# A change to a kernel

A Trainium2 kernel in Tile. Each change is traced through the code before it is run; then its result is given, and at the end why.

## The inputs

From the reference program:

~~~python
kernel_name = 'mk_adj_resnorm_d4_adj_256_372c4f'
~~~

The reference program's inputs, by name, type and shape:

~~~text
x: float32 [4096, 256]
adj: int32 [4096, 4096]
L0_gnn_positions: float32 [4096, 3]
L0_gnn_curv_feats: float32 [4096, 6]
L0_gnn_W: float32 [256, 256]
L0_gnn_a_l: float32 [8, 32]
L0_gnn_a_r: float32 [8, 32]
L0_gnn_Wc: float32 [8, 6]
L0_gnn_gate: float32 []
L1_gnn_W_fc: float32 [256, 256]
L1_gnn_b_fc: float32 [256]
L1_gnn_w_att: float32 [512]
L1_gnn_b_att: float32 []
L2_gnn_W: float32 [4, 256, 64]
L2_gnn_a1: float32 [4, 64]
L2_gnn_a2: float32 [4, 64]
L2_gnn_Wr: float32 [256, 256]
L2_gnn_br: float32 [256]
L2_gnn_gamma: float32 [256]
L2_gnn_beta: float32 [256]
L3_gnn_W0: float32 [256, 256]
L3_gnn_W1: float32 [256, 256]
L3_gnn_a1: float32 [512, 1]
L3_gnn_W2: float32 [256, 256]
L3_gnn_a2: float32 [512, 1]
L3_gnn_W3: float32 [256, 256]
L3_gnn_a3: float32 [512, 1]
~~~

## The kernel

This version passes the check below. Parts that the changes do not touch are left out, as marked.

~~~python
from contextlib import ExitStack
import concourse.bass as bass
import concourse.tile as tile
from concourse import mybir
from concourse._compat import with_exitstack
from concourse.masks import make_identity
F32 = mybir.dt.float32
F32R = mybir.dt.float32r
BF16 = mybir.dt.bfloat16
U8 = mybir.dt.uint8
I32 = mybir.dt.int32
AF = mybir.ActivationFunctionType
ALU = mybir.AluOpType
AX = mybir.AxisListType
PSUM = bass.MemoryType.PSUM
DRAM = bass.MemoryType.DRAM
P = 128
IC = 512
# ... lines 19 to 24 stand in the diff
    N = out.shape[0]
    NT = N // P
    NIC = N // IC
    ITS = IC // P
    ctx.enter_context(nc.allow_non_contiguous_dma(reason="small parameters and replicated rows"))
    const = ctx.enter_context(tc.tile_pool(name="const", bufs=1))
    carry = ctx.enter_context(tc.tile_pool(name="carry", bufs=2))
    epi = ctx.enter_context(tc.tile_pool(name="epi", bufs=2))
    dram = ctx.enter_context(tc.tile_pool(name="dram", bufs=1, space=DRAM))
    ident = const.tile([P, P], F32, name="ident")
    make_identity(nc, ident)
    ones = const.tile([P, P], F32, name="ones")
    nc.vector.memset(ones, 1.0)
# ... lines 38 to 43 stand in the diff
            self.w, self.wt, self.scores, self.pre = w, wt, scores, pre
            self.f2 = carry.tile([P, NT, nh], F32, name=f"{name}_f2", tag="f2")
            self.xs = carry.tile([P, 2, NT], F32, name=f"{name}_xs", tag="xs")
            self.cs = carry.tile([P, nh, C // nh + 1], F32, name=f"{name}_cs", tag="cs")
        def prepare(self, st, ps):
            self.ps = ps
            nh, nf = self.nh, self.nf
            wp = st.enter_context(tc.tile_pool(name=f"{self.name}_w", bufs=1))
            self.xp = st.enter_context(tc.tile_pool(name=f"{self.name}_x", bufs=2))
            wx = wp.tile([P, 2, C + nf], F32, name="wx")
# ... lines 54 to 65 left out
            if self.pre is not None:
                pre = wp.tile([P, 2, C], F32, name="pre")
                nc.gpsimd.dma_start(pre, self.pre.rearrange("(k p) o -> p k o", p=P))
                both = wp.tile([P, 2, C + nf], F32, name="both")
                for mt in range(2):
                    pw = ps([P, C + nf], "pw")
                    for kt in range(2):
                        nc.tensor.matmul(pw, pre[:, kt, mt * P:(mt + 1) * P], wx[:, kt, :], start=kt == 0, stop=kt == 1)
# ... lines 74 to 82 stand in the diff
                bcol = wp.tile([P, 2, 1], F32, name="bcol")
                nc.gpsimd.dma_start(bcol, self.bias.rearrange("(k p o) -> p k o", p=P, o=1))
                wide = wp.tile([P, 2, P], F32, name="bwide")
                nc.vector.tensor_copy(wide, bcol.to_broadcast([P, 2, P]))
                pb = ps([P, nf], "pb")
                for kt in range(2):
# ... lines 89 to 93 left out
        def rows(self, T, x):
            nh, ps = self.nh, self.ps
            pt = ps([P, 2, P], "xT_p")
            xT = self.xp.tile([P, 2, P], F32, name="xT")
# ... lines 98 to 102 left out
            for kt in range(2):
                nc.tensor.matmul(ph, xT[:, kt, :], self.wx[:, kt, 0:C + nh], start=kt == 0, stop=kt == 1)
            ph_h = ph[:, 0:C].rearrange("p (h d) -> p h d", h=nh)
            if self.bias is None:
                nc.any.tensor_copy(self.V(T), ph_h)
                nc.vector.tensor_copy(self.f2[:, T, :], ph[:, C:])
            else:
# ... lines 110 to 120 stand in the diff
                    nc.tensor.matmul(pr, xT[:, kt, :], self.wr[:, kt, :], start=kt == 0, stop=kt == 1)
                self.extra[1](T, pr)
        def sums(self):
            nh = self.nh
            total = self.xp.tile([P, 2, 1], F32, name="total")
            nc.vector.tensor_reduce(total, self.xs, AX.X, ALU.add)
            wide = self.xp.tile([P, 2, P], F32, name="total_w", bufs=1)
            nc.vector.tensor_copy(wide, total.to_broadcast([P, 2, P]))
            pc = self.ps([P, C], "pc")
# ... lines 130 to 138 left out
    def extremes(pool, ps, f2, nh, more=None):
        hl = pool.tile([P, 2 if more is None else 3, nh], F32, name="hl")
        by_head = f2.rearrange("p t h -> p h t")
        nc.vector.tensor_reduce(hl[:, 0, :], by_head, AX.X, ALU.max)
        nc.vector.tensor_reduce(hl[:, 1, :], by_head, AX.X, ALU.min)
        nc.vector.tensor_scalar_mul(hl[:, 1, :], hl[:, 1, :], -1.0)
        if more is not None:
            nc.vector.tensor_reduce(hl[:, 2, :], more.rearrange("p t h -> p h t"), AX.X, ALU.max)
        k = hl.shape[1] * nh
        pt = ps([k, P], "spread_p")
        nc.tensor.transpose(pt, hl.rearrange("p a h -> p (a h)"), ident)
        best = pool.tile([k, 1], F32, name="spread_b")
        nc.vector.tensor_reduce(best, pt, AX.X, ALU.max)
        wide = pool.tile([k, P], F32, name="spread_w")
        nc.vector.tensor_copy(wide, best.to_broadcast([k, P]))
        pb = ps([P, k], "spread_q")
        nc.tensor.transpose(pb, wide, ident[0:k, 0:k])
        res = pool.tile([P, hl.shape[1], nh], F32, name="spread_r")
        nc.vector.tensor_copy(res.rearrange("p a h -> p (a h)"), pb)
        return hl, res
    def shifts(pool, high, neg_low, s, name):
        shape = list(high.shape)
        neg_M = pool.tile(shape, F32, name=f"{name}_neg_M")
        nc.vector.tensor_scalar_mul(neg_M, high, -1.0)
        v_shift = pool.tile(shape, F32, name=f"{name}_v_shift")
        nc.vector.tensor_scalar_mul(v_shift, high, -0.75)
        nc.vector.scalar_tensor_tensor(v_shift, neg_low, 0.25, v_shift, ALU.mult, ALU.add)
        sc = pool.tile(shape, F32, name=f"{name}_sc")
        nc.vector.tensor_sub(sc, high, neg_low)
        nc.vector.tensor_scalar_mul(sc, sc, 0.5 * s)
        return neg_M, v_shift, sc
    def row_factors(pool, ps, hl, fT, s, r_d, width, name):
        nh = fT.shape[0]
        ends = pool.tile([nh, 2], F32, name="ends")
        for k in range(2):
            pt = ps([nh, P], "ends_p")
            nc.tensor.transpose(pt, hl[:, k, :], ident)
            nc.vector.tensor_reduce(ends[:, k:k + 1], pt, AX.X, ALU.max)
        neg_M, _, sc = shifts(pool, ends[:, 0:1], ends[:, 1:2], s, name)
        for i in range(0, N, width):
            f = fT[:, i:i + width]
            nc.vector.tensor_scalar(f, f, neg_M, ends[:, 1:2], ALU.max, ALU.min)
            nc.scalar.activation(f, f, AF.Exp, bias=sc, scale=s)
            nc.sync.dma_start(r_d[:, i:i + width], f)
    def moments(y, mv):
        st = epi.tile([P, nc.vector.BN_STATS_DIM], F32, name="bn_st")
# ... lines 185 to 197 left out
    def quotients(num, den, cs, nh, it):
        d = C // nh
        emp = epi.tile([P, 1], F32, name="emp")
        nc.vector.tensor_scalar(emp, den[:, 0, :], 0.0, None, ALU.is_equal)
        fixed = epi.tile([P, nh, d + 1], F32, name="fixed")
        nc.vector.scalar_tensor_tensor(fixed[:, :, 0:d], cs[:, :, 0:d], emp, num, ALU.mult, ALU.add)
        nc.vector.scalar_tensor_tensor(fixed[:, :, d:], cs[:, :, d:], emp, den, ALU.mult, ALU.add)
        rden = epi.tile([P, nh, 1], F32, name="rden")
        nc.vector.reciprocal(rden, fixed[:, :, d:])
        y = epi.tile([P, C], F32, name=f"y{it}", bufs=1)
        nc.vector.tensor_tensor(y.rearrange("p (h d) -> p h d", h=nh), fixed[:, :, 0:d],
                                rden.to_broadcast([P, nh, d]), ALU.mult)
        return y
    def residual_norm(ys, res, dst, i0):
        mv = epi.tile([P, len(ys), 2], F32, name="mv")
        for it, y in enumerate(ys):
            xr = epi.tile([P, C], F32, name="xr")
            nc.sync.dma_start(xr, res[i0 + it * P:i0 + (it + 1) * P, :])
            nc.gpsimd.tensor_add(y, y, xr)
            moments(y, mv[:, it, :])
        rs = epi.tile([P, len(ys)], F32, name="rs")
        inv_std(mv, rs)
# ... lines 220 to 283 stand in the diff
                nc.gpsimd.dma_start(gate, a["L0_gate"][0].partition_broadcast(CF))
                nc.vector.tensor_scalar_mul(wc, wc, gate)
                rep = cp.tile([CF, L, CF], F32, name="rep")
# ... lines 287 to 294 stand in the diff
                nc.vector.tensor_scalar_mul(wcol, pw, 2.0)
                delta = cp.tile([KF, L], F32, name="delta")
# ... lines 297 to 337 stand in the diff
                    proj.rows(T, xt)
                proj.sums()
                f2, csb = proj.f2, proj.cs
# ... lines 341 to 438 stand in the diff
        m = pool.tile([P, nk, TG, IC], U8, name="mask")
# ... lines 440 to 451 stand in the diff
        return [quotients(t[:, 0:C].unsqueeze(1), t[:, C:C + 1].unsqueeze(1), cs, 1, it) for it, t in enumerate(acc)]
    def vector_scores(pairs):
        return [(kt, 0, P, col, vec[kt * P:(kt + 1) * P, :]) for col, vec in pairs for kt in range(2)]
    s2 = dram.tile([N, C], F32, name="s2")
    s3 = dram.tile([N, C], F32, name="s3")
    V1_d = dram.tile([NT, P, C], F32, name="V1_d")
    with ExitStack() as st:
        xp = st.enter_context(tc.tile_pool(name="l1_px", bufs=4))
# ... lines 460 to 467 left out
        for T in range(NT):
# ... lines 469 to 473 left out
    va = ctx.enter_context(tc.tile_pool(name="va", bufs=1))
    H2, D2 = 4, C // 4
    def layer1(proj, nxt):
        with ExitStack() as st:
# ... lines 478 to 488 left out
                V = work.tile([P, C + 2], F32, name="V")
# ... lines 490 to 494 left out
            for ic in range(NIC):
# ... lines 496 to 507 left out
                ys = wide_quotients(acc, proj.cs)
# ... lines 509 to 514 left out
    nc.gpsimd.dma_start(gamma, a["L2_gamma"].partition_broadcast(P))
    beta = vp.tile([P, C], F32, name="beta")
    nc.gpsimd.dma_start(beta, a["L2_beta"].partition_broadcast(P))
    br = vp.tile([P, C], F32, name="br")
    nc.gpsimd.dma_start(br, a["L2_br"].partition_broadcast(P))
    def residual(T, pr):
# ... lines 521 to 527 stand in the diff
            lp = st.enter_context(tc.tile_pool(name="l2", bufs=1))
            two = st.enter_context(tc.tile_pool(name="l2_two", bufs=2))
            work = st.enter_context(tc.tile_pool(name="l2_work", bufs=3))
            pool = st.enter_context(tc.tile_pool(name="l2_ps", bufs=1, space=PSUM))
            ps = tags(pool, ["pa", "pb"])
# ... lines 533 to 539 stand in the diff
                nc.scalar.activation(v[:, :, h], proj.f2[:, :, h], AF.Exp, bias=v_shift[:, h:h + 1])
                nc.scalar.activation(t_[:, :, h], proj.f2[:, :, h], AF.Exp, bias=sc[:, h:h + 1], scale=-s)
            for T in range(NT):
                nc.vector.tensor_tensor(V[:, T], V[:, T], v[:, T, :].unsqueeze(2).to_broadcast([P, H2, D2 + 1]),
                                        ALU.mult)
            num = [[pool.tile([P, IC], F32, name=f"num{q}{k}") for k in range(nk)] for q in range(H2 // 2)]
# ... lines 546 to 548 left out
            for ic in range(NIC // nk):
                i0 = ic * W
                R = two.tile([P, H2, nk, IC], F32, name="R")
                nc.sync.dma_start(R.rearrange("p h k i -> p h (k i)"), r_d[:, i0:i0 + W].partition_broadcast(P))
                for T in range(NT):
                    if T % TG == 0:
# ... lines 555 to 561 stand in the diff
                    for q in range(H2 // 2):
                        for k in range(nk):
                            for e in range(2):
                                nc.tensor.matmul(num[q][k][e * D2:(e + 1) * D2, :], V[:, T, 2 * q + e, 0:D2],
                                                 ws[2 * q + e][:, k], **edge)
# ... lines 567 to 571 left out
                sbs = []
                for k in range(nk):
                    sb = lp.tile([P, H2 // 2 + 1, IC], F32, name=f"sb{k}")
# ... lines 575 to 577 left out
                for k in range(nk):
                    j0 = i0 + k * IC
                    ys = []
                    for it in range(ITS):
                        pt = ps([P, H2 // 2 + 1, P], "pt")
# ... lines 583 to 589 left out
                        r = epi.tile([P, C], F32, name="xr")
# ... lines 591 to 594 left out
                    inv_std(mv, rs)
                    for it, y in enumerate(ys):
                        normed(y, y, mv[:, it, :], rs[:, it:it + 1])
                        nc.gpsimd.tensor_mul(y, y, gamma)
                        nc.gpsimd.tensor_add(y, y, beta)
# ... lines 600 to 606 stand in the diff
            two = st.enter_context(tc.tile_pool(name=f"l3_{n}_two", bufs=2))
            work = st.enter_context(tc.tile_pool(name=f"l3_{n}_work", bufs=4))
            pool = st.enter_context(tc.tile_pool(name=f"l3_{n}_ps", bufs=1, space=PSUM))
            ps = tags(pool, ["pa", "pb"])
            _, fs = extremes(lp, ps, proj.f2, 1)
            neg_M, v_shift, sc = shifts(lp, fs[:, 0, :], fs[:, 1, :], s, f"l3_{n}")
            v = lp.tile([P, NT], F32, name="v")
            t_ = lp.tile([P, NT], F32, name="t_")
            nc.scalar.activation(v, proj.f2[:, :, 0], AF.Exp, bias=v_shift)
            nc.scalar.activation(t_, proj.f2[:, :, 0], AF.Exp, bias=sc, scale=-s)
# ... lines 617 to 623 stand in the diff
                    if ic == 0:
                        nc.vector.tensor_scalar_mul(V[:, T], V[:, T], v[:, T:T + 1])
                    if T % TG == 0:
                        m = masks(work, ic, 1, T)
                    w = work.tile([P, IC], F32, name="w")
# ... lines 629 to 634 left out
                ys = wide_quotients(acc, proj.cs)
# ... lines 636 to 641 left out
            if nxt is not None:
                nxt.sums()
    scores = []
    for h in range(H2):
        kt, p0 = divmod(h * D2, P)
        scores.append((kt, p0, D2, h, a["L2_a1"][h:h + 1, :].rearrange("o d -> d o")))
# ... lines 648 to 657 stand in the diff
        V = pool.tile([P, NT, C + 1], F32, name=f"V3_{n}", tag="V")
# ... lines 659 to 673 stand in the diff
    from concourse.bass_utils import run_bass_kernel_spmd
    g = {k: np.asarray(v) for k, v in inputs.items()}
    w2 = g["L2_gnn_W"].transpose(1, 0, 2).reshape(C, C)
    arrays = {
        "x": g["x"],
# ... lines 679 to 717 left out
~~~

## The check

Each version is built for the chip and then run in the instruction-level simulator with its race detector on. The run must end, and the outputs must be finite and agree with the reference within bounds. A version can fail by a data race, a semaphore race, a deadlock, NaN or inf, wrong values, a read of memory that it has not written, or a refusal by the build. The simulator fills memory that was never written with NaN and refuses most reads of bytes that still belong to an earlier tile. Tile gives a tile its slot at its first write; tiles of one tag take their slots in the order in which the code first writes them, while other ready work may be reordered; a deadlock over slots is found when the kernel is built.

## Change 1, to the kernel above

~~~diff
--- before.py
+++ after.py
@@ -19,6 +19,8 @@
 C = 256
 EPS = 1e-5
 NOT_EDGE = -1e30
+SLOT_TILES = [29, 21, 18, 17, 15, 15, 14, 13, 13, 12, 12, 11, 11, 11, 10, 10,
+              10, 10, 10, 9, 9, 9, 9, 9, 9, 9, 8, 8, 8, 8, 8, 8]
 @with_exitstack
 def gnn_stack(ctx: ExitStack, tc: tile.TileContext, a: dict, out: bass.AP):
     nc = tc.nc
@@ -38,6 +40,12 @@
     eps = const.tile([P, 1], F32, name="eps")
     nc.vector.memset(eps, EPS)
     mask_d = dram.tile([NIC, P, NT, IC], U8, name="mask_d")
+    def tags(pool, names):
+        count = [0]
+        def ps(shape, name):
+            count[0] += 1
+            return pool.tile(shape, F32, name=name, tag=names[count[0] % len(names)])
+        return ps
     class Projection:
         def __init__(self, name, nh, scores, nf, w, wt, V=None, f1=None, bias=None, pre=None, extra=None):
             self.name, self.nh, self.nf, self.V, self.f1, self.bias, self.extra = name, nh, nf, V, f1, bias, extra
@@ -74,9 +82,6 @@
                     nc.vector.tensor_copy(both[:, mt, :], pw)
                 wx = both
             self.wx = wx
-            if self.f1 == "wide":
-                self.w1 = wp.tile([P, 2, P], F32, name="w1")
-                nc.vector.tensor_copy(self.w1, wx[:, :, C + nh:C + nh + 1].to_broadcast([P, 2, P]))
             if self.bias is not None:
                 self.bx = wp.tile([P, C + nh], F32, name="bx")
                 nc.gpsimd.dma_start(self.bx[:, 0:C], self.bias.partition_broadcast(P))
@@ -110,11 +115,10 @@
                 nc.vector.tensor_add(self.V(T), ph_h, self.bx[:, 0:C].rearrange("p (h d) -> p h d", h=nh))
                 nc.vector.tensor_add(self.f2[:, T, :], ph[:, C:], self.bx[:, C:])
             if self.f1 is not None:
-                rows, lhs = (P, self.w1) if self.f1 == "wide" else (nh, self.wx[:, :, C + nh:])
-                pf = ps([rows, P], "pf")
+                pf = ps([nh, P], "pf")
                 for kt in range(2):
-                    nc.tensor.matmul(pf, lhs[:, kt, :], xT[:, kt, :], start=kt == 0, stop=kt == 1)
-                nc.vector.tensor_copy(self.F1[:, T * P:(T + 1) * P], pf)
+                    nc.tensor.matmul(pf, self.wx[:, kt, C + nh:], xT[:, kt, :], start=kt == 0, stop=kt == 1)
+                self.f1(T, pf)
             if self.extra is not None:
                 pr = ps([P, C], "pr")
                 for kt in range(2):
@@ -220,64 +224,49 @@
         for it, y in enumerate(ys):
             normed(y, y, mv[:, it, :], rs[:, it:it + 1])
             nc.sync.dma_start(dst[i0 + it * P:i0 + (it + 1) * P, :], y)
+    def f1_rows(proj, f_d):
+        def sink(T, pf):
+            f = proj.xp.tile([proj.nh, P], F32, name="f1")
+            nc.vector.tensor_copy(f, pf)
+            nc.sync.dma_start(f_d[:, T * P:(T + 1) * P], f)
+        return sink
     def project_rows(proj, ys, i0):
         for it, y in enumerate(ys):
             proj.rows(i0 // P + it, y)
     H0, D0, CF = 8, 32, 6
-    CH = 512
     L = 16
-    G = CH // L
-    JR = 2
+    G = P // L
     KF = CF * L
     KD = KF + 1
-    KT = KD + L
+    VW = H0 * (D0 + 1)
+    TW = VW + H0 + KF
+    NC = N // P
+    BL = 4
+    JR = 4
+    ON_ACT = 3
     s1 = dram.tile([N, C], F32, name="s1")
-    not_edge_d = dram.tile([N, N], F32, name="not_edge_d")
     def layer0():
         lin = 1.0 - 0.2
-        NCH = N // CH
-        CW = 512
         with ExitStack() as st:
             lp = st.enter_context(tc.tile_pool(name="l0", bufs=1))
-            conv = st.enter_context(tc.tile_pool(name="l0_conv", bufs=2))
             r_d = dram.tile([H0, N], F32, name="r0_d")
-            V_d = dram.tile([NT, P, H0, D0 + 1], F32, name="V0_d")
-            t_ = lp.tile([P, NT, H0], F32, name="t0")
-            def rows_of_not_edges(ic, k):
-                r0 = ic * CH + (k // (N // CW)) * P
-                c0 = (k % (N // CW)) * CW
-                ai = conv.tile([P, CW], I32, name="ai")
-                nc.sync.dma_start(ai, a["adj"][r0:r0 + P, c0:c0 + CW])
-                ne = conv.tile([P, CW], F32, name="ne")
-                nc.scalar.activation(ne, ai, AF.Relu, bias=1.0, scale=-1.0)
-                nc.gpsimd.dma_start(not_edge_d[r0:r0 + P, c0:c0 + CW], ne)
-            def mask_bytes(k):
-                j0, c0 = (k // (N // CW)) * P, (k % (N // CW)) * CW
-                ai = conv.tile([P, CW], I32, name="at")
-                nc.sync.dma_start(ai, a["adjT"][j0:j0 + P, c0:c0 + CW])
-                mb = conv.tile([P, CW], U8, name="mb")
-                nc.vector.tensor_scalar(mb, ai, 0.0, None, ALU.is_gt)
-                nc.gpsimd.dma_start(mask_d[c0 // IC:(c0 + CW) // IC, :, k // (N // CW), :].rearrange("c p i -> p c i"),
-                                    mb.rearrange("p (c i) -> p c i", i=IC))
-            PIECES = CH // P * (N // CW)
-            for k in range(PIECES):
-                rows_of_not_edges(0, k)
-            cj = lp.tile([KD, N], F32, name="cj")
-            nc.vector.memset(cj[KF:KD, :], 1.0)
-            for l in range(L):
-                nc.sync.dma_start(cj[l * CF:(l + 1) * CF, :], a["curvT"])
-            ci = lp.tile([KD, 2, N // L], F32, name="ci")
+            table = dram.tile([N + 1, TW], F32, name="table0")
+            cells = a["adjT"].rearrange("j (c i) -> (j c) i", i=P)
+            ci = lp.tile([KD, 3, N // L], F32, name="ci")
             nc.vector.memset(ci[KF:KD], 0.0)
             cw = lp.tile([P, NT, H0], F32, name="cw")
-            kw = lp.tile([KT, H0, L], F32, name="kw")
+            kw = lp.tile([KD, H0, L], F32, name="kw")
             with tc.tile_pool(name="l0_c", bufs=1) as cp, tc.tile_pool(name="l0_cps", bufs=1, space=PSUM) as cps:
                 craw = cp.tile([P, N // L // P, KF], F32, name="craw")
                 nc.sync.dma_start(craw, a["curv"].rearrange("(a g l) f -> g a (l f)", g=P, l=L))
+                cj = cp.tile([CF, N], F32, name="cj")
+                nc.sync.dma_start(cj, a["curvT"])
                 for k in range(N // L // P):
                     pt = cps.tile([KF, P], F32, name="ci_p")
                     nc.tensor.transpose(pt, craw[:, k, :], ident)
                     nc.vector.tensor_copy(ci[0:KF, 0, k * P:(k + 1) * P], pt)
                 nc.vector.tensor_scalar_mul(ci[0:KF, 1, :], ci[0:KF, 0, :], 0.5)
+                nc.vector.tensor_scalar_mul(ci[0:KF, 2, :], ci[0:KF, 0, :], -1.0)
                 wc = cp.tile([CF, H0], F32, name="wc")
                 nc.gpsimd.dma_start(wc, a["L0_WcT"])
                 gate = cp.tile([CF, 1], F32, name="gate")
@@ -287,8 +276,13 @@
                 nc.vector.tensor_copy(rep, ident[0:CF, 0:CF].unsqueeze(1).to_broadcast([CF, L, CF]))
                 pj = cps.tile([P, NT, H0], F32, name="cw_p")
                 for T in range(NT):
-                    nc.tensor.matmul(pj[:, T, :], cj[0:CF, T * P:(T + 1) * P], wc, start=True, stop=True)
+                    nc.tensor.matmul(pj[:, T, :], cj[:, T * P:(T + 1) * P], wc, start=True, stop=True)
                 nc.vector.tensor_copy(cw, pj)
+                rng = cp.tile([CF, 2], F32, name="rng")
+                nc.vector.tensor_reduce(rng[:, 0:1], cj, AX.X, ALU.max)
+                nc.vector.tensor_reduce(rng[:, 1:2], cj, AX.X, ALU.min)
+                nc.vector.tensor_scalar_mul(rng[:, 1:2], rng[:, 1:2], 0.5)
+                nc.vector.tensor_sub(rng[:, 0:1], rng[:, 0:1], rng[:, 1:2])
                 pw = cps.tile([KF, H0], F32, name="wc_p")
                 nc.tensor.matmul(pw, rep.rearrange("p l f -> p (l f)"), wc, start=True, stop=True)
                 wcol = cp.tile([KF, H0], F32, name="wcol")
@@ -297,41 +291,140 @@
                 nc.vector.tensor_reduce(delta, ident[0:KF, 0:KF].rearrange("p (l f) -> p l f", f=CF), AX.X, ALU.add)
                 nc.vector.tensor_tensor(kw[0:KF], delta.unsqueeze(1).to_broadcast([KF, H0, L]),
                                         wcol.unsqueeze(2).to_broadcast([KF, H0, L]), ALU.mult)
-                rng = cp.tile([KF, 2], F32, name="rng")
-                nc.vector.tensor_reduce(rng[:, 0:1], cj[0:KF, :], AX.X, ALU.max)
-                nc.vector.tensor_reduce(rng[:, 1:2], cj[0:KF, :], AX.X, ALU.min)
-                nc.vector.tensor_scalar_mul(rng[:, 1:2], rng[:, 1:2], 0.5)
-                nc.vector.tensor_sub(rng[:, 0:1], rng[:, 0:1], rng[:, 1:2])
-                kw_part = cp.tile([KF, 2, H0, L], F32, name="kw_part")
-                nc.vector.tensor_scalar_max(kw_part[:, 0], kw[0:KF], 0.0)
-                nc.vector.tensor_scalar_min(kw_part[:, 1], kw[0:KF], 0.0)
+                part = cp.tile([CF, 2, H0, 1], F32, name="wc_part")
+                nc.vector.tensor_scalar(part[:, 0, :, 0], wc, 2.0, 0.0, ALU.mult, ALU.max)
+                nc.vector.tensor_scalar(part[:, 1, :, 0], wc, 2.0, 0.0, ALU.mult, ALU.min)
+                wide = cp.tile([CF, 2, H0, L], F32, name="wc_wide")
+                nc.vector.tensor_copy(wide, part.to_broadcast([CF, 2, H0, L]))
                 pc = cps.tile([1, H0 * L], F32, name="pc")
                 for k in range(2):
-                    nc.tensor.matmul(pc, rng[:, k:k + 1], kw_part[:, k].rearrange("p h l -> p (h l)"),
-                                     start=k == 0, stop=k == 1)
+                    nc.tensor.matmul(pc, rng[:, k:k + 1], wide[:, k].rearrange("p h l -> p (h l)"), start=k == 0, stop=k == 1)
                 neg_pc = cp.tile([1, H0 * L], F32, name="neg_pc")
                 nc.vector.tensor_scalar_mul(neg_pc, pc, -1.0)
                 nc.sync.dma_start(kw[KF:KD].rearrange("p h l -> p (h l)"), neg_pc)
-                sel = cp.tile([L, H0, L], F32, name="sel")
-                nc.vector.tensor_scalar_mul(sel, ident[0:L, 0:L].unsqueeze(1).to_broadcast([L, H0, L]), NOT_EDGE)
-                nc.sync.dma_start(kw[KD:KT], sel)
+            kw_flat = kw.rearrange("p h l -> p (h l)")
+            far = lp.tile([P, P], BF16, name="far")
+            nc.vector.tensor_scalar_mul(far, ident, NOT_EDGE)
+            ones_b = lp.tile([P, P], BF16, name="ones_b")
+            nc.vector.memset(ones_b, 1.0)
+            zeros = lp.tile([P, IC], BF16, name="zeros")
+            nc.vector.memset(zeros, 0.0)
+            upto = lp.tile([P, P], BF16, name="upto")
+            nc.gpsimd.affine_select(upto, ones_b, pattern=[[1, P]], compare_op=ALU.is_ge, fill=0.0, base=0,
+                                    channel_multiplier=-1)
+            count_i = lp.tile([P, P], I32, name="count_i")
+            nc.gpsimd.iota(count_i, pattern=[[1, P]], base=0, channel_multiplier=0)
+            count = lp.tile([P, P], BF16, name="count")
+            nc.vector.tensor_copy(count, count_i)
+            tiles = lp.tile([P, NT], BF16, name="tiles")
+            nc.vector.tensor_scalar_add(tiles, count[:, 0:NT], -float(NT))
+            row_i = lp.tile([P, 1], I32, name="row_i")
+            nc.gpsimd.iota(row_i, pattern=[[0, 1]], base=0, channel_multiplier=1)
+            row = lp.tile([P, 1], F32, name="row")
+            nc.vector.tensor_copy(row, row_i)
+            go_on = lp.tile([P, BL, NT], F32, name="go_on")
+            nc.vector.memset(go_on, 1.0)
+            nc.vector.memset(go_on[:, :, 0:1], 0.0)
+            sizes = lp.tile([P, NC], F32, name="sizes")
+            adj_pool = st.enter_context(tc.tile_pool(name="l0_adj", bufs=2))
+            lists = st.enter_context(tc.tile_pool(name="l0_list", bufs=2))
+            pool = st.enter_context(tc.tile_pool(name="l0_ps", bufs=1, space=PSUM))
+            ps = tags(pool, ["pa", "pb"])
+            def edges(c):
+                ai = adj_pool.tile([P, N], I32, name="ai")
+                nc.sync.dma_start(ai, a["adj"][c * P:(c + 1) * P, :])
+                ab = adj_pool.tile([P, N], BF16, name="ab")
+                for k in range(2):
+                    half = slice(k * N // 2, (k + 1) * N // 2)
+                    nc.scalar.activation(ab[:, half], ai[:, half], AF.Relu)
+                return ab
+            def flags(f, k, ab):
+                pf = ps([P, NT], "flags")
+                for T in range(NT):
+                    nc.tensor.matmul(pf[:, T:T + 1], ab[:, T * P:(T + 1) * P], ones_b[:, 0:1], start=True, stop=True)
+                nc.vector.tensor_scalar(f[:, k, :], pf, 0.0, None, ALU.is_gt)
+            def places(c0, f):
+                flat = f.rearrange("p b t -> p (b t)")
+                upto_p = ps([P, BL * NT], "upto_p")
+                nc.tensor.matmul(upto_p, upto, flat, start=True, stop=True)
+                total_p = ps([P, BL * NT], "total_p")
+                nc.tensor.matmul(total_p, ones_b, flat, start=True, stop=True)
+                x = lists.tile([P, BL * NT], F32, name="place")
+                nc.vector.tensor_tensor_scan(x, go_on.rearrange("p b t -> p (b t)"), total_p, 0.0, ALU.mult, ALU.add)
+                nc.vector.tensor_copy(sizes[:, c0:c0 + BL], x.rearrange("p (b t) -> p b t", b=BL)[:, :, NT - 1])
+                nc.vector.tensor_sub(x, x, total_p)
+                nc.vector.tensor_add(x, x, upto_p)
+                nc.vector.tensor_mul(x, x, flat)
+                xi = lists.tile([P, 3, BL * NT], I32, name="place_i")
+                nc.vector.tensor_scalar_add(xi[:, 0], x, -1.0)
+                nc.vector.tensor_single_scalar(xi[:, 1], xi[:, 0], 7, op=ALU.arith_shift_right)
+                nc.vector.tensor_single_scalar(xi[:, 2], xi[:, 0], P - 1, op=ALU.bitwise_and)
+                at = lists.tile([P, 2, BL, NT], BF16, name="place_b")
+                nc.vector.tensor_copy(at.rearrange("p k b t -> p k (b t)"), xi[:, 1:])
+                return at
+            def listed(c, at, b):
+                A = SLOT_TILES[c]
+                here = lists.tile([P, NT, P], BF16, name="here")
+                nc.vector.tensor_tensor(here, count.unsqueeze(1).to_broadcast([P, NT, P]),
+                                        at[:, 1, b, :].unsqueeze(2).to_broadcast([P, NT, P]), ALU.is_equal)
+                rhs = lists.tile([P, NT, 2, A], BF16, name="rhs")
+                nc.vector.tensor_tensor(rhs[:, :, 1, :], count[:, 0:A].unsqueeze(1).to_broadcast([P, NT, A]),
+                                        at[:, 0, b, :].unsqueeze(2).to_broadcast([P, NT, A]), ALU.is_equal)
+                nc.vector.tensor_tensor(rhs[:, :, 0, :], rhs[:, :, 1, :], tiles.unsqueeze(2).to_broadcast([P, NT, A]),
+                                        ALU.mult)
+                nc.vector.tensor_scalar_mul(rhs[:, :, 1, :], rhs[:, :, 1, :], row)
+                pl = ps([P, 2, A], "list_p")
+                for T in range(NT):
+                    nc.tensor.matmul(pl, here[:, T, :], rhs[:, T], start=T == 0, stop=T == NT - 1)
+                x = lists.tile([P, 2, A], F32, name="list")
+                nc.vector.tensor_copy(x, pl)
+                nc.vector.scalar_tensor_tensor(x[:, 0], x[:, 0], float(P), x[:, 1], ALU.mult, ALU.add)
+                idx = lists.tile([P, 2, A], I32, name="idx")
+                nc.vector.tensor_scalar_add(idx[:, 0], x[:, 0], float(N))
+                nc.vector.tensor_scalar(x[:, 1], x[:, 0], float(N), float(N - 1), ALU.add, ALU.min)
+                nc.vector.tensor_scalar(idx[:, 1], x[:, 1], float(NC), float(c), ALU.mult, ALU.add)
+                return idx
+            fs = {}
+            ats = {}
+            idxs = {}
+            def list_step(c):
+                if c + 2 * BL < NC:
+                    k, b = divmod(c + 2 * BL, BL)
+                    if b == 0:
+                        fs[k] = lists.tile([P, BL, NT], BF16, name="f")
+                    flags(fs[k], b, edges(c + 2 * BL))
+                    if b == BL - 1:
+                        ats[k] = places(k * BL, fs.pop(k))
+                if 0 <= c + BL < NC:
+                    k, b = divmod(c + BL, BL)
+                    idxs[c + BL] = listed(c + BL, ats[k], b)
+            for c in range(-2 * BL, -BL):
+                list_step(c)
             with ExitStack() as pr:
                 pp = pr.enter_context(tc.tile_pool(name="l0_pro", bufs=1))
                 xp = pr.enter_context(tc.tile_pool(name="l0_px", bufs=4))
-                pps = pr.enter_context(tc.tile_pool(name="l0_pps", bufs=6, space=PSUM))
-                def ps(shape, name):
+                pps = pr.enter_context(tc.tile_pool(name="l0_pps", bufs=5, space=PSUM))
+                def ps_p(shape, name):
                     return pps.tile(shape, F32, name=name, tag="p")
-                V = pp.tile([P, NT, H0, D0 + 1], F32, name="V0")
-                nc.vector.memset(V[:, :, :, D0:], 1.0)
+                V = pp.tile([P, NT, TW], F32, name="V0")
+                by_head = V[:, :, 0:VW].rearrange("p t (h d) -> p t h d", h=H0)
+                nc.vector.memset(by_head[:, :, :, D0:], 1.0)
+                curv = pp.tile([P, NT, 1, CF], F32, name="curv")
+                nc.sync.dma_start(curv[:, :, 0, :], a["curv"].rearrange("(t p) f -> p t f", p=P))
+                nc.vector.tensor_copy(V[:, :, VW + H0:].rearrange("p t (l f) -> p t l f", f=CF),
+                                      curv.to_broadcast([P, NT, L, CF]))
+                none = pp.tile([1, TW], F32, name="none")
+                nc.vector.memset(none, 0.0)
+                nc.sync.dma_start(table[N:N + 1, :], none)
                 scores = []
                 for h in range(H0):
                     kt, p0 = divmod(h * D0, P)
                     scores.append((kt, p0, D0, h, a["L0_a_r"][h:h + 1, :].rearrange("o d -> d o")))
                     scores.append((kt, p0, D0, H0 + h, a["L0_a_l"][h:h + 1, :].rearrange("o d -> d o")))
+                fT = pp.tile([H0, N], F32, name="fT0")
                 proj = Projection("p0", H0, scores, 2 * H0, a["L0_Wio"], a["L0_Woi"],
-                                  V=lambda T: V[:, T, :, 0:D0], f1="rows")
-                proj.F1 = fT = pp.tile([H0, N], F32, name="fT0")
-                proj.prepare(pr, ps)
+                                  V=lambda T: by_head[:, T, :, 0:D0], f1=lambda T, pf: nc.vector.tensor_copy(fT[:, T * P:(T + 1) * P], pf))
+                proj.prepare(pr, ps_p)
                 for T in range(NT):
                     xt = xp.tile([P, C], F32, name="xt")
                     nc.sync.dma_start(xt, a["x"][T * P:(T + 1) * P, :])
@@ -341,98 +434,135 @@
                 with tc.tile_pool(name="l0_st", bufs=1) as sp:
                     g = sp.tile([P, NT, H0], F32, name="g0")
                     nc.vector.tensor_sub(g, f2, cw)
-                    hl, fs = extremes(sp, ps, f2, H0, more=g)
-                    neg_M, v_shift, sc = shifts(sp, fs[:, 0, :], fs[:, 1, :], lin, "l0")
+                    hl, top = extremes(sp, ps_p, f2, H0, more=g)
+                    neg_M, v_shift, sc = shifts(sp, top[:, 0, :], top[:, 1, :], lin, "l0")
                     nc.vector.tensor_sub(v_shift, v_shift, neg_M)
-                    nc.vector.tensor_sub(v_shift, v_shift, fs[:, 2, :])
+                    nc.vector.tensor_sub(v_shift, v_shift, top[:, 2, :])
                     v = sp.tile([P, NT, H0], F32, name="v0")
                     for h in range(H0):
                         nc.scalar.activation(v[:, :, h], g[:, :, h], AF.Exp, bias=v_shift[:, h:h + 1])
-                        nc.scalar.activation(t_[:, :, h], f2[:, :, h], AF.Exp, bias=sc[:, h:h + 1], scale=-lin)
-                    row_factors(sp, ps, hl, fT, lin, r_d, N, "l0r")
+                        nc.scalar.activation(V[:, :, VW + h], f2[:, :, h], AF.Exp, bias=sc[:, h:h + 1], scale=-lin)
                     for T in range(NT):
-                        nc.vector.tensor_tensor(V[:, T], V[:, T],
+                        nc.vector.tensor_tensor(by_head[:, T], by_head[:, T],
                                                 v[:, T, :].unsqueeze(2).to_broadcast([P, H0, D0 + 1]), ALU.mult)
-                        nc.sync.dma_start(V_d[T], V[:, T])
+                        nc.sync.dma_start(table[T * P:(T + 1) * P, :], V[:, T, :])
+                    row_factors(sp, ps_p, hl, fT, lin, r_d, N, "l0r")
+            for c in range(-BL, 0):
+                list_step(c)
             two = st.enter_context(tc.tile_pool(name="l0_two", bufs=2))
             three = st.enter_context(tc.tile_pool(name="l0_three", bufs=3))
-            ps_acc = st.enter_context(tc.tile_pool(name="l0_acc", bufs=1, space=PSUM))
+            got = st.enter_context(tc.tile_pool(name="l0_got", bufs=10))
+            ps_acc = st.enter_context(tc.tile_pool(name="l0_acc", bufs=2, space=PSUM))
             ps_s = st.enter_context(tc.tile_pool(name="l0_s", bufs=2, space=PSUM))
-            acc = [ps_acc.tile([P, CH], F32, name=f"acc0_{q}") for q in range(H0 // 2)]
-            for q in range(H0 // 2):
-                nc.vector.memset(acc[q], 0.0)
-            kw_flat = kw.rearrange("p h l -> p (h l)")
-            def differences(ic, jp, part, d):
-                i0, j0 = ic * CH, jp * JR * P
-                if part == 0:
-                    d = two.tile([KT, G, JR * P], F32, name="d")
-                    nc.sync.dma_start(d[KD:KT], not_edge_d[i0:i0 + CH, j0:j0 + JR * P].rearrange("(g l) j -> l g j", l=L))
-                for g in range(part * G // JR, (part + 1) * G // JR):
-                    k = ic * G + g
-                    nc.vector.tensor_scalar(d[0:KD, g, :], cj[:, j0:j0 + JR * P], ci[:, 0, k:k + 1], ci[:, 1, k:k + 1],
-                                            ALU.max, ALU.subtract)
-                return d
-            def pair_terms(d, T):
-                e = two.tile([P, H0, CH], F32, name="e")
-                by_group = e.rearrange("p h (g l) -> p g h l", l=L)
-                for q in range(G // 8):
-                    s = ps_s.tile([P, 8, H0, L], F32, name="s")
-                    for g in range(8):
-                        nc.tensor.matmul(s[:, g], d[:, q * 8 + g, (T % JR) * P:(T % JR + 1) * P], kw_flat,
-                                         start=True, stop=True)
-                    nc.scalar.activation(by_group[:, q * 8:(q + 1) * 8], s, AF.Exp)
-                return e
-            def attend(R, T, e):
-                b = three.tile([P, H0, D0 + 1], F32, name="b")
-                nc.sync.dma_start(b, V_d[T])
-                for h in range(H0):
-                    nc.vector.scalar_tensor_tensor(e[:, h, :], R[:, h, :], t_[:, T, h:h + 1], e[:, h, :],
-                                                   ALU.max, ALU.mult)
-                for h in range(H0):
-                    o = 64 * (h % 2)
-                    nc.tensor.matmul(acc[h // 2][o:o + D0 + 1, :], b[:, h, :], e[:, h, :], start=T == 0,
-                                     stop=T == NT - 1)
-            steps = [(ic, T) for ic in range(NCH) for T in range(NT)]
-            d = None
-            for part in range(JR):
-                d = differences(0, 0, part, d)
-            nxt = d
-            es = {}
-            R = None
-            for k in range(len(steps) + 1):
-                if k < len(steps):
-                    ic, T = steps[k]
-                    if T % JR == 0:
-                        d = nxt
-                    es[k] = pair_terms(d, T)
-                if k > 0:
-                    ic, T = steps[k - 1]
-                    i0 = ic * CH
-                    if T == 0:
-                        R = two.tile([P, H0, CH], F32, name="R0")
-                        nc.sync.dma_start(R, r_d[:, i0:i0 + CH].partition_broadcast(P))
-                    attend(R, T, es.pop(k - 1))
-                    if T == NT - 1:
+            def mask_bytes(k):
+                j, ic = divmod(k, NIC)
+                ai = two.tile([P, IC], I32, name="at")
+                nc.sync.dma_start(ai, a["adjT"][j * P:(j + 1) * P, ic * IC:(ic + 1) * IC])
+                mb = two.tile([P, IC], U8, name="mb")
+                nc.vector.tensor_scalar(mb, ai, 0.0, None, ALU.is_gt)
+                nc.sync.dma_start(mask_d[ic, :, j, :], mb)
+            class Block:
+                def __init__(self, c, t0, n, idx):
+                    self.c, self.t0, self.n = c, t0, n
+                    self.rows, self.far = [], []
+                    for k in range(t0, t0 + n):
+                        g = got.tile([P, TW], F32, name="g")
+                        m = got.tile([P, P], I32, name="m")
+                        if idx is None:
+                            nc.sync.dma_start(g, table[k * P:(k + 1) * P, :])
+                            nc.sync.dma_start(m, a["adjT"][k * P:(k + 1) * P, c * P:(c + 1) * P])
+                        else:
+                            nc.gpsimd.indirect_dma_start(g[:, :], None, table[:, :],
+                                                         bass.IndirectOffsetOnAxis(ap=idx[:, 0, k:k + 1], axis=0))
+                            nc.gpsimd.indirect_dma_start(m[:, :], None, cells,
+                                                         bass.IndirectOffsetOnAxis(ap=idx[:, 1, k:k + 1], axis=0))
+                        self.rows.append(g)
+                        self.far.append(m)
+                def differences(self):
+                    n = self.n * P
+                    pt = ps([KF, JR * P], "cj_p")
+                    for k, g in enumerate(self.rows):
+                        nc.tensor.transpose(pt[:, k * P:(k + 1) * P], g[:, VW + H0:], ident)
+                    cj = two.tile([KD, JR * P], F32, name="cj")
+                    nc.vector.memset(cj[KF:KD, :], 1.0)
+                    nc.scalar.copy(cj[0:KF, 0:n], pt[:, 0:n])
+                    self.d = two.tile([KD, G, JR * P], F32, name="d")
+                    for g in range(G):
+                        k = self.c * G + g
+                        if g < G - ON_ACT:
+                            nc.vector.tensor_scalar(self.d[:, g, 0:n], cj[:, 0:n], ci[:, 0, k:k + 1], ci[:, 1, k:k + 1],
+                                                    ALU.max, ALU.subtract)
+                        else:
+                            nc.scalar.activation(self.d[:, g, 0:n], cj[:, 0:n], AF.Relu, bias=ci[:, 2, k:k + 1])
+                def pair_terms(self, k):
+                    ne = three.tile([P, P], BF16, name="ne")
+                    nc.scalar.activation(ne, self.far[k], AF.Relu, bias=1.0, scale=-1.0)
+                    by_group = ne.rearrange("p (g l) -> p g l", l=L)
+                    s = ps_s.tile([P, G, H0, L], F32, name="s")
+                    for q in range(0, G, 4):
+                        nc.tensor.matmul(s[:, q:q + 4], far,
+                                         by_group[:, q:q + 4].unsqueeze(2).to_broadcast([P, 4, H0, L]),
+                                         start=True, stop=False)
+                        for g in range(q, q + 4):
+                            nc.tensor.matmul(s[:, g], self.d[:, g, k * P:(k + 1) * P], kw_flat, start=False, stop=g == q + 3)
+                    e = three.tile([P, H0, P], F32, name="e")
+                    nc.scalar.activation(e.rearrange("p h (g l) -> p g h l", l=L), s, AF.Exp)
+                    return e
+            def chunk(c, n, idx, after):
+                R = two.tile([P, H0, P], F32, name="R0")
+                nc.sync.dma_start(R, r_d[:, c * P:(c + 1) * P].partition_broadcast(P))
+                acc = ps_acc.tile([P, H0 // 2, P], F32, name="acc0")
+                nc.tensor.matmul(acc, zeros[0:1, 0:P], zeros[0:1, :], start=True, stop=False)
+                for t0 in range(0, n, JR):
+                    blk = Block(c, t0, min(JR, n - t0), idx)
+                    blk.differences()
+                    for k in range(blk.n):
+                        e = blk.pair_terms(k)
+                        g = blk.rows[k]
+                        for h in range(H0):
+                            nc.vector.scalar_tensor_tensor(e[:, h, :], R[:, h, :], g[:, VW + h:VW + h + 1], e[:, h, :],
+                                                           ALU.max, ALU.mult)
+                        for h in range(H0):
+                            o = 64 * (h % 2)
+                            nc.tensor.matmul(acc[o:o + D0 + 1, h // 2, :], g[:, h * (D0 + 1):(h + 1) * (D0 + 1)], e[:, h, :],
+                                             start=False, stop=t0 + k == n - 1)
+                        after()
+                sb = two.tile([97, H0 // 2, P], F32, name="sb0")
+                nc.any.tensor_copy(sb, acc[0:97])
+                pt = ps([P, H0 // 2, P], "sums0")
+                for q in range(H0 // 2):
+                    nc.tensor.transpose(pt[:, q, 0:97], sb[:, q, :], ident[0:97, 0:97])
+                sums = pt.rearrange("p q (b d) -> p (q b) d", b=2)
+                return quotients(sums[:, :, 0:D0], sums[:, :, D0:D0 + 1], csb, H0, c % ITS)
+            todo = iter(range(NT * NIC))
+            def convert():
+                k = next(todo, None)
+                if k is not None:
+                    mask_bytes(k)
+            ys = []
+            for c in range(NC):
+                list_step(c)
+                ys.append(chunk(c, SLOT_TILES[c], idxs.pop(c), convert))
+                if len(ys) == ITS:
+                    residual_norm(ys, a["x"], s1, (c + 1 - ITS) * P)
+                    ys = []
+            for k in todo:
+                mask_bytes(k)
+            room = lp.tile([P, NC], F32, name="room")
+            for c in range(NC):
+                nc.vector.memset(room[:, c:c + 1], float(SLOT_TILES[c] * P))
+            nc.vector.tensor_sub(sizes, sizes, room)
+            worst = lp.tile([P, 1], F32, name="worst")
+            nc.vector.tensor_reduce(worst, sizes, AX.X, ALU.max)
+            over = lp.tile([P, 1], I32, name="over")
+            nc.vector.tensor_scalar(over, worst, 0.0, None, ALU.is_gt)
+            with tc.If(nc.values_load(over[0:1, 0:1], min_val=0, max_val=1) > 0):
+                ys = []
+                for c in range(NC):
+                    ys.append(chunk(c, NT, None, lambda: None))
+                    if len(ys) == ITS:
+                        residual_norm(ys, a["x"], s1, (c + 1 - ITS) * P)
                         ys = []
-                        sbs = []
-                        for q in range(H0 // 2):
-                            sb = two.tile([97, CH], F32, name=f"sb0_{q}", bufs=1)
-                            nc.any.tensor_copy(sb, acc[q][0:97, :])
-                            sbs.append(sb)
-                        for it in range(CH // P):
-                            pt = ps_s.tile([P, H0 // 2, P], F32, name="sums0", tag="s")
-                            for q in range(H0 // 2):
-                                nc.tensor.transpose(pt[:, q, 0:97], sbs[q][:, it * P:(it + 1) * P], ident[0:97, 0:97])
-                            sums = pt.rearrange("p q (b d) -> p (q b) d", b=2)[:, :, 0:D0 + 1]
-                            ys.append(quotients(sums[:, :, 0:D0], sums[:, :, D0:], csb, H0, it))
-                        residual_norm(ys, a["x"], s1, i0)
-                if k < len(steps):
-                    ic, T = steps[k]
-                    if k + JR < len(steps):
-                        nxt = differences(*((ic, T // JR + 1) if T + JR < NT else (ic + 1, 0)), T % JR, nxt)
-                    if ic + 1 < NCH:
-                        rows_of_not_edges(ic + 1, T)
-                    mask_bytes(ic * NT + T)
     layer0()
     TG = 4
     def masks(pool, ic, nk, T):
@@ -440,12 +570,6 @@
         for k in range(nk):
             nc.sync.dma_start(m[:, k], mask_d[ic + k, :, T:T + TG, :])
         return m
-    def tags(pool, names):
-        count = [0]
-        def ps(shape, name):
-            count[0] += 1
-            return pool.tile(shape, F32, name=name, tag=names[count[0] % len(names)])
-        return ps
     def wide_accumulators(pool):
         return [pool.tile([P, C + 2], F32, name="acc", bufs=6) for _ in range(ITS)]
     def wide_quotients(acc, cs):
@@ -521,7 +645,7 @@
         r = epi.tile([P, C], F32, name="xr")
         nc.vector.tensor_add(r, pr, br)
         nc.gpsimd.dma_start(res_d[T * P:(T + 1) * P, :], r)
-    def layer2(proj, fT, V, nxt):
+    def layer2(proj, f_d, V, nxt):
         nk, s = 2, 1.0 - 0.2
         W = nk * IC
         with ExitStack() as st:
@@ -533,7 +657,10 @@
             r_d = dram.tile([H2, N], F32, name="l2_r")
             hl, fs = extremes(lp, ps, proj.f2, H2)
             _, v_shift, sc = shifts(lp, fs[:, 0, :], fs[:, 1, :], s, "l2")
-            row_factors(lp, ps, hl, fT, s, r_d, W, "l2r")
+            with tc.tile_pool(name="l2_f", bufs=1) as fp:
+                fT = fp.tile([H2, N], F32, name="fT2")
+                nc.sync.dma_start(fT, f_d)
+                row_factors(fp, ps, hl, fT, s, r_d, W, "l2r")
             v = lp.tile([P, NT, H2], F32, name="v")
             t_ = lp.tile([P, NT, H2], F32, name="t_")
             for h in range(H2):
@@ -555,7 +682,7 @@
                         m = masks(work, ic * nk, nk, T)
                     ws = []
                     for h in range(H2):
-                        w = work.tile([P, nk, IC], F32, name="w", bufs=5)
+                        w = work.tile([P, nk, IC], F32, name="w", bufs=8)
                         nc.vector.scalar_tensor_tensor(w, R[:, h], t_[:, T, h:h + 1], m[:, :, T % TG, :], ALU.max, ALU.mult)
                         ws.append(w)
                     edge = dict(start=T == 0, stop=T == NT - 1)
@@ -600,7 +727,7 @@
                     residual_norm(ys, s2, s3, j0)
                     project_rows(nxt, ys, j0)
             nxt.sums()
-    def layer3(n, proj, F1, V, nxt):
+    def layer3(n, proj, f_d, V, nxt):
         s = 1.0 - 0.01
         with ExitStack() as st:
             lp = st.enter_context(tc.tile_pool(name=f"l3_{n}", bufs=1))
@@ -617,7 +744,8 @@
             for ic in range(NIC):
                 i0 = ic * IC
                 R = two.tile([P, IC], F32, name="R")
-                nc.vector.tensor_scalar(R, F1[:, i0:i0 + IC], neg_M, fs[:, 1, :], ALU.max, ALU.min)
+                nc.sync.dma_start(R, f_d[0, i0:i0 + IC].partition_broadcast(P))
+                nc.vector.tensor_scalar(R, R, neg_M, fs[:, 1, :], ALU.max, ALU.min)
                 nc.scalar.activation(R, R, AF.Exp, bias=sc, scale=s)
                 acc = wide_accumulators(pool)
                 for T in range(NT):
@@ -648,10 +776,10 @@
         scores.append((kt, p0, D2, H2 + h, a["L2_a2"][h:h + 1, :].rearrange("o d -> d o")))
     V2 = va.tile([P, NT, H2, D2 + 1], F32, name="V2", tag="V")
     nc.vector.memset(V2[:, :, :, D2:], 1.0)
-    fT2 = va.tile([H2, N], F32, name="fT2", tag="F")
-    p2 = Projection("p2", H2, scores, 2 * H2, a["L2_Wio"], a["L2_Woi"], V=lambda T: V2[:, T, :, 0:D2], f1="rows",
+    f2_d = dram.tile([H2, N], F32, name="f2_d")
+    p2 = Projection("p2", H2, scores, 2 * H2, a["L2_Wio"], a["L2_Woi"], V=lambda T: V2[:, T, :, 0:D2],
                     extra=(a["L2_Wr"], residual))
-    p2.F1 = fT2
+    p2.f1 = f1_rows(p2, f2_d)
     layer1(p1, p2)
     vb = ctx.enter_context(tc.tile_pool(name="vb", bufs=1))
     def third(n, pool):
@@ -659,15 +787,16 @@
         nc.vector.memset(V[:, :, C:], 1.0)
         att = a[f"L3_a{n}"]
         proj = Projection(f"p3_{n}", 1, vector_scores([(0, att[C:]), (1, att[0:C])]), 2, a[f"L3_W{n}io"], a[f"L3_W{n}oi"],
-                          V=lambda T: V[:, T, 0:C].unsqueeze(1), f1="wide", pre=a["L3_W0oi"] if n == 1 else None)
-        proj.F1 = pool.tile([P, N], F32, name=f"F1_{n}", tag="F")
-        return proj, V
-    p, V = third(1, vb)
-    layer2(p2, fT2, V2, p)
+                          V=lambda T: V[:, T, 0:C].unsqueeze(1), pre=a["L3_W0oi"] if n == 1 else None)
+        f_d = dram.tile([1, N], F32, name=f"f3_{n}_d")
+        proj.f1 = f1_rows(proj, f_d)
+        return proj, V, f_d
+    p, V, f_d = third(1, vb)
+    layer2(p2, f2_d, V2, p)
     for n in (1, 2, 3):
-        nxt = third(n + 1, va if n == 1 else vb) if n < 3 else (None, None)
-        layer3(n, p, p.F1, V, nxt[0])
-        p, V = nxt
+        nxt = third(n + 1, va if n == 1 else vb) if n < 3 else (None, None, None)
+        layer3(n, p, f_d, V, nxt[0])
+        p, V, f_d = nxt
 def kernel(**inputs):
     import numpy as np
     import concourse.bacc as bacc
~~~

### Trace

1. The hunks in order.
 - `SLOT_TILES` is added: 32 entries, so NC = NT = 32 and N = 4096.
 - `tags` moves earlier in the file.
 - The wide `f1` path goes and `f1` becomes a sink. `f1_rows` sends the rows to DRAM.
 - Layer 0 is rewritten. It gets a DRAM `table` of [4097, 368] and index lists in pool `lists` (bufs=2). It gets `adj_pool` (2), PSUM tags `pa`/`pb` (1 each), `l0_pps` (5), `got` (10), `acc0` (2) and `s` (2). `indirect_dma_start` gathers are added, with a fallback under `tc.If`.
 - Layer 2 loads `fT` from DRAM and `w` gets 8 bufs. Layer 3 loads `R` by broadcast. The callers pass `f_d`.

2. PSUM space. `l0_cps` has four one-bank tags and closes before `l0_ps` opens. In the prologue, pa + pb + 5 gives 7 banks. In the main phase, `s` is [P, 8, 8, 16] fp32 = 4096 bytes = 2 banks, times 2 bufs = 4. `acc0` is 2 KiB times 2 bufs = 2 banks. With pa and pb the total is 8, which exactly fits.

3. Do the accumulation groups in `s` clear each other? For q=0, the matmul with `far` writes `s[:, 0:4]`, 512 columns, one bank, with start=True. Four fp32 matmuls with start=False follow in that bank. For q=4 the second bank is used. The Trainium skill's PSUM page says that start clears the bits of that bank alone, so each group adds onto its own seed. `acc` is opened by one K=1 zero matmul over 128 partitions and 512 columns, which sets all the bits. The later start=False writes at partitions 0..32 and 64..96 accumulate. Sound.

4. The list arithmetic. `upto[k, m]` is 1 for m ≥ k, so `upto_p` is an inclusive prefix over partitions. The scan with `go_on` zero at t=0 gives inclusive sums over tiles for each chunk. Subtracting `total_p` and adding `upto_p` gives the place plus one, and multiplying by `flat` leaves 0 for rows not listed. After -1 an unlisted row is -1. Its shift gives -1, which matches no `count`, so its `rhs` is zero. A listed j gives (T-32)*128 + p, and +4096 restores j. An empty slot gives 4096, the row `none` fills with zeros. For cells, `min` with 4095 keeps the index at 4095*32 + c at most, inside 131072. bf16 holds -32..127 exactly.

5. The ACT groups use relu(cj - ci), while the vector groups use max(cj, ci) - ci/2. For a fixed i the two differ by ci/2, independent of j, so the quotient cancels the factor. Row 96 has ci = 0 and cj = 1, and both forms give 1. No mismatch there.

6. Lifetimes of `ats`. `places(k)` runs at c = 4k-5, and `listed` uses it at c = 4k-4 .. 4k-1. `ats[k+1]` is made at c = 4k-1. At most two are live, and bufs=2 holds them.

7. Lifetimes of `idx`, the same question. `idxs[c + BL] = listed(c + BL, ats[k], b)` makes a list four chunks ahead. `idx = lists.tile([P, 2, A], I32, name="idx")` has no own bufs and no distinct name, so it shares two slots. The loop `for c in range(-BL, 0)` makes idx(0), idx(1), idx(2) and idx(3). Step c=0 makes idx(4) before `chunk(0, ..., idxs.pop(0))`. The only readers of idx(0) are the gathers of chunk 0, all 29 of them. So idx(2)'s first write waits for slot 0, which is released after the 29th pair of gathers.

8. Is that only a delay? Tile may run other ready work, so chunk 0 may be scheduled ahead of idx(2)'s write. Whether chunk 0 can finish without anything queued behind idx(2) must be followed.
 - `listed(2)`: `list_p` is copied to `x` (tag `list`, 2 slots). `nc.vector.tensor_scalar_add(idx[:, 0], x[:, 0], float(N))` cannot run, so x(2) is held.
 - `listed(3)`: x(3) takes the other slot. idx(3) comes after idx(2), so x(3) is held too.
 - `listed(4)` at c=0: `here` and `rhs` are free and the matmuls write `list_p`(4) into one of `pa`/`pb`. `nc.vector.tensor_copy(x, pl)` needs a third `list` slot, which x(2) has not given up. So `list_p`(4) keeps its PSUM tag.

9. Chunk 0 has n = 29 and JR = 4, hence 8 blocks. Each calls `ps([KF, JR * P], "cj_p")`, and `tags` alternates. After `list_p`(4) in, say, `pa`, block 0 takes `pb` and block 1 takes `pa`. The tag has one slot and `list_p`(4) holds it. First writes within a tag keep code order, so block 1's transposes wait for x(4), thus for idx(2), thus for idx(0)'s release.

10. Can idx(0) still get all its readers past block 1? The gathers need `g` and `m` slots, 10 each. Block 0 uses 4 and frees them after its attention matmuls. Block 1 uses 4 that its blocked transposes hold. The remaining 6 slots cover block 2 and two tiles of block 3, so gathers for k = 0..13 can run. Gather k = 14 needs the slot of k = 4, held by block 1. That leaves k = 14..28 unissued, so idx(0) stays held. The chain closes: idx(2) → release of idx(0) → gather 14 → g(4) → block 1's `cj_p` → `list_p`(4) → x(4) → x(2) → idx(2).

11. Step 10 does not depend on the parity: if `list_p`(4) sits in `pb`, the alternation still gives block 1 the same tag. Running `list_p`(4) late does not help, since `cj_p` of block 1 comes behind it in that tag. The two calls of step 0 between them, `flags` for chunk 8 and `listed(4)`, come before chunk 0 in the code.

12. Could the build refuse earlier for another reason? SBUF in the prologue: `ai` and `ab` take 48 KiB, `lists` about 26 and `V0` 46. `fT0` takes 16, and the rest is small, well under 208 KiB. No gather touches PSUM. Moving width is at most 512. Partition starts are 0, 64 and 96. `tensor_tensor_scan` and the last add in `places` each take one PSUM input. `values_load` has no printed rule against it, and the Trainium skill does not say.

13. Later layers. Each `f_d` is written through `f1_rows` before `layer2` or `layer3` loads it, and Tile tracks the DRAM tile. `w` with 8 bufs costs 3 × 4 KiB more per partition in layer 2, where the `fT2` buffer has left `va`. Nothing there comes before the layer 0 finding.

14. Weighing: the arithmetic and banks hold, but the lists look four chunks ahead with two `idx` slots. The cycle passes only through slot waits, the code order of first writes within a tag and true dependencies, so no reordering avoids it. It is met when slots are allotted at build. The forecast is a deadlock.

Verdict before the run: it deadlocks (chance of passing: 5 in 100).

### Result

The version deadlocked.

~~~text
DeadlockException: Deadlock detected!
Tile p2_cs_64073 (needed by I-68372, InstMemset from kernel.py::136) is waiting for a slot of tag 'cs' of pool 'carry' (bufs=2); all of that tag's slots are held by p0_cs_394, p1_cs_63529.
Tile xr_6078 (needed by I-6079, InstDMACopy from kernel.py::219) is waiting for a slot of tag 'xr' (without tag= or offset=, a tile's tag is its name) of pool 'epi' (bufs=2); all of that tag's slots are held by xr_6066, xr_6072.
Tile idx_1371 (needed by I-1372, InstTensorScalarPtr from kernel.py::383) is waiting for a slot of tag 'idx' (without tag= or offset=, a tile's tag is its name) of pool 'l0_list' (bufs=2); all of that tag's slots are held by idx_1201, idx_1286.
Tile list_1570 (needed by I-1571, InstTensorCopy from kernel.py::380) is waiting for a slot of tag 'list' (without tag= or offset=, a tile's tag is its name) of pool 'l0_list' (bufs=2); all of that tag's slots are held by list_1368, list_1469.
Tile ab_5116 (needed by I-5117, InstActivation from kernel.py::339) is waiting for a slot of tag 'ab' (without tag= or offset=, a tile's tag is its name) of pool 'l0_adj' (bufs=2); all of that tag's slots are held by ab_3008, ab_4136.
Tile here_5169 (needed by I-5170, InstTensorTensor from kernel.py::368) is waiting for a slot of tag 'here' (without tag= or offset=, a tile's tag is its name) of pool 'l0_list' (bufs=2); all of that tag's slots are held by here_3045, here_4173.
Tile rhs_5171 (needed by I-5172, InstTensorTensor from kernel.py::371) is waiting for a slot of tag 'rhs' (without tag= or offset=, a tile's tag is its name) of pool 'l0_list' (bufs=2); all of that tag's slots are held by rhs_3047, rhs_4175.
Tile ai_6934 (needed by I-6935, InstDMACopy from kernel.py::335) is waiting for a slot of tag 'ai' (without tag= or offset=, a tile's tag is its name) of pool 'l0_adj' (bufs=2); all of that tag's slots are held by ai_5114, ai_6102.
[cut]
~~~

## Trying a fix

Steps 7 to 10 found it. idx_1371 (line 383) is idx(2), blocked by idx_1201 and idx_1286, chunks 0 and 1; list_1570 (line 380) is x(4), blocked by list_1368 and list_1469. The message is cut. Five lists, `c` through `c + BL`, need slots.

~~~diff
--- before.py
+++ after.py
@@ -380,5 +380,5 @@
                 nc.vector.tensor_copy(x, pl)
                 nc.vector.scalar_tensor_tensor(x[:, 0], x[:, 0], float(P), x[:, 1], ALU.mult, ALU.add)
-                idx = lists.tile([P, 2, A], I32, name="idx")
+                idx = lists.tile([P, 2, A], I32, name="idx", bufs=BL + 1)
                 nc.vector.tensor_scalar_add(idx[:, 0], x[:, 0], float(N))
                 nc.vector.tensor_scalar(x[:, 1], x[:, 0], float(N), float(N - 1), ALU.add, ALU.min)
~~~

With five slots idx(0) to idx(4) fit before chunk 0 reads, and idx(5) reuses the slot that chunk 0's gathers release earlier in the code. `place_b` needs only its two. Three more slots of at most 256 bytes add under 1 KiB per partition, against an estimated 190 KiB in the main phase. The remaining risk is a fault the deadlock hid, in the indirect gathers or under `tc.If`; a pass is likely. Chance of passing: 82 in 100.

The patched version stopped with an error in the simulator.

~~~text
RuntimeError: I-2979: start=False matmul into acc0_1579 outside an open accumulation group in that PSUM bank (none started, already stopped, or the data belongs to another group): missing start=True?
~~~

### A second try, on top of the first

The deadlock is gone, so its cause and patch were right; a fault it hid now shows. The message says that I-2979, a `start=False` matmul, reaches acc0_1579 outside an open group. Chunk 0 opens `acc` once over the whole bank, but `stop=t0 + k == n - 1` is true for all eight heads of tile 28. Head 0 therefore closes the group on the quadrants that hold partitions 0 to 32, and head 2 still adds there in other columns of the bank. The numbers, about 1400 after the accumulator, fit that last tile. The change's stop condition set this off. One stop must follow every addition and cover what the opening covered. Stopping only at head 7 could leave the lower quadrants open, so a closing zero matmul is used. The groups in `s` already stop once, on their last matmul.

~~~diff
--- before.py
+++ after.py
@@ -526,6 +526,7 @@
                             o = 64 * (h % 2)
                             nc.tensor.matmul(acc[o:o + D0 + 1, h // 2, :], g[:, h * (D0 + 1):(h + 1) * (D0 + 1)], e[:, h, :],
-                                             start=False, stop=t0 + k == n - 1)
+                                             start=False, stop=False)
                         after()
+                nc.tensor.matmul(acc, zeros[0:1, 0:P], zeros[0:1, :], start=False, stop=True)
                 sb = two.tile([97, H0 // 2, P], F32, name="sb0")
                 nc.any.tensor_copy(sb, acc[0:97])
~~~

Every head matmul now runs while the group is open, and the closing matmul has the shape of the opening one, so all partitions and columns stop together. It adds zero, leaving the sums as they are, and takes no new space. The `tc.If` path calls the same `chunk` and gets the same cure. What has not yet been reached, the later chunks, the fallback block and layers 1 to 3, may hold another fault. Chance of passing: 80 in 100.

The patched version passed the check.

The pass confirms five `idx` slots and the closing matmul; the patched version was not run on a chip. The list overlap stays, at the price of three slots and one zero matmul per `chunk` call. It cures both faults for the check. The second try's "One stop must follow every addition" is too strong: heads 6 and 7 could each close their own partitions. The message names no head, and no run took head 7 alone.

## Why change 1 failed

The deciding rule is in the statement of the check: a tile takes its slot at its first write, and tiles of one tag do so in code order. Before the change layer 0 built no lists, so nothing ran four chunks ahead. At step c the lists c to c+4 are live, and `bufs=BL + 1` gives exactly those five slots.

The second rule is the simulator's: a matmul with `start=False`, called as here, needs a group that is still open there. The old layer 0 gave each bank two heads on separate quadrants, and each head opened and closed its own group. The change put four pairs of heads in one bank under one opening, but kept a stop per head. The Trainium skill's PSUM page says that the stop flag has no observable effect on trn2, so the second patch only quiets the check: the closing matmul adds zero, and on a chip the sums would be the same without it. The first patch removes a real fault, the shortage of `idx` slots.

On a chip. The build stops while the instructions are being ordered, so no program exists and nothing reaches a chip.

The trace in hindsight. The forecast of a deadlock was right. Step 7 decided it, and steps 8 to 10 closed the cycle. The first try's pass through the build bears out the shortage of `idx` slots; the tag alternation of step 9 and the stop at gather 14 recount correctly, but no printed message shows them.

Step 3 looked at how the groups start and called `acc` sound without asking when its group stops. The run after the first patch refused that group, so "Sound" does not hold for the check, though the sums it describes are right.

One number is false. Step 12 says "`lists` about 26". With `here` at 16384 bytes, `rhs` 7424, `place_i` 3072, `place` and `place_b` 1024 each, `f` 512, `list` and `idx` 512 each, the pool takes 30464 bytes, about 29.75 KiB. The verdict does not rest on it.

To carry over. When a change produces tiles several steps ahead of their reader, count the tiles of that tag written before the oldest one's last read, and compare with `bufs`. If there are too few slots, follow the blocked write through the other tags it holds to see whether the oldest reader depends on them. When several outputs share one accumulation group, check its stops as well as its start: for the simulator, with matmuls called as here, no addition with `start=False` may follow a stop in the part of the bank which that stop closed, unless a new group is opened there.
